# A change to a kernel

A Trainium2 kernel in Tile for eight cores. Each change is traced through the code before it is run; then its result is given, and at the end why.

## The inputs

From the reference program:

~~~python
kernel_name = 'mk_xattn_ffn_d1_seqx_r2_ea7b79'
~~~

The reference program's inputs, by name, type and shape, before any split over the cores:

~~~text
x: bfloat16 [32, 100, 512]
ctx_1024: bfloat16 [32, 722, 512]
L0_xattn_ln_g: bfloat16 [512]
L0_xattn_ln_b: bfloat16 [512]
L0_xattn_w_in: bfloat16 [1024, 512]
L0_xattn_wp_w1: bfloat16 [128, 256]
L0_xattn_wp_b1: bfloat16 [128]
L0_xattn_wp_ln_g: bfloat16 [128]
L0_xattn_wp_ln_b: bfloat16 [128]
L0_xattn_wp_w2: bfloat16 [3, 128]
L0_xattn_wp_b2: bfloat16 [3]
L0_xattn_w_out: bfloat16 [512, 1024]
L0_xattn_b_out: bfloat16 [512]
L0_ffn_W: bfloat16 [8, 512, 512]
L0_ffn_b: bfloat16 [8, 512]
L0_ffn_logits: bfloat16 [8]
L0_ffn_u: bfloat16 [8]
~~~

## The kernel

This version passes the check below.

~~~python
from contextlib import ExitStack
import concourse.bass as bass
import concourse.tile as tile
from concourse import mybir
from concourse.masks import make_identity
BF = mybir.dt.bfloat16
F32 = mybir.dt.float32
U32 = mybir.dt.uint32
AF = mybir.ActivationFunctionType
ALU = mybir.AluOpType
AX = mybir.AxisListType
NB, NQ, NM, D, H, HD = 4, 100, 722, 512, 8, 128
NT = 6
NQ_ALL, NM_ALL = 32 * NQ, 32 * NM
GROUPS = [list(range(8))]
EPS = 1e-5
def input_shard_spec():
    dim0 = (("core_a", "core_b", "hbm"), None, None)
    return {"x": dim0, "ctx_1024": dim0}
def kernel(tc, ins, outs):
    nc = tc.nc
    V, A, G, PE, SP = nc.vector, nc.scalar, nc.gpsimd, nc.tensor, nc.sync
    out = outs[0]
    rows = [min(128, NM - t * 128) for t in range(NT)]
    A.preload_act_table_set("natural_log_exp_and_others")
    with ExitStack() as st:
        cp = st.enter_context(tc.sbuf_pool(name="const", bufs=1))
        sm = st.enter_context(tc.sbuf_pool(name="small", bufs=4))
        kk = st.enter_context(tc.sbuf_pool(name="kk", bufs=2))
        c3 = st.enter_context(tc.sbuf_pool(name="ctxp", bufs=3))
        early = ExitStack()
        ep = early.enter_context(tc.sbuf_pool(name="early", bufs=1))
        wk = early.enter_context(tc.sbuf_pool(name="earlyw", bufs=2))
        kp = st.enter_context(tc.psum_pool(name="kp", bufs=3))
        tp = st.enter_context(tc.psum_pool(name="tp", bufs=2))
        mp = st.enter_context(tc.psum_pool(name="mp", bufs=3))
        st.enter_context(tc.manual_schedule(engines={mybir.EngineType.PE, mybir.EngineType.Pool, mybir.EngineType.DVE, mybir.EngineType.Activation}))
        xt = cp.tile([NQ + 1, NB, D], BF, name="xt")
        gb8 = cp.tile([8, 128], BF, name="gb8")
        ctx = [c3.tile([128, NT, D], BF, name=f"ctx{b}", tag="ctx") for b in range(NB)]
        win = ep.tile([128, H, D], BF, name="win")
        cin = ins["ctx_1024"]
        def load_ctx(b, lo, hi):
            t1 = min(hi, 5)
            SP.dma_start(
                out=ctx[b][:, lo:t1, :],
                in_=cin[b, lo * 128:t1 * 128, :].rearrange("(t p) d -> p t d", p=128),
            )
            if hi == 6:
                SP.dma_start(out=ctx[b][:rows[5], 5, :], in_=cin[b, 640:NM, :])
        wv = ins["L0_xattn_w_in"].rearrange("(h p) d -> p h d", p=128)
        A.dma_start(out=gb8[0:4, :], in_=ins["L0_xattn_ln_g"].rearrange("(k p) -> k p", p=128))
        A.dma_start(out=gb8[4:8, :], in_=ins["L0_xattn_ln_b"].rearrange("(k p) -> k p", p=128))
        load_ctx(0, 0, 3)
        SP.dma_start(out=win[:, 0:4, :], in_=wv[:, 0:4, :])
        SP.dma_start(out=win[:, 4:8, :], in_=wv[:, 4:8, :])
        load_ctx(0, 3, 6)
        SP.dma_start(out=xt[:NQ], in_=ins["x"].rearrange("b n d -> n b d"))
        uu = cp.tile([1, 8], BF, name="uu")
        lg = cp.tile([1, 8], BF, name="lg")
        A.dma_start(out=uu[:], in_=ins["L0_ffn_u"][:].unsqueeze(0))
        A.dma_start(out=lg[:], in_=ins["L0_ffn_logits"][:].unsqueeze(0))
        load_ctx(1, 0, 6)
        load_ctx(2, 0, 6)
        for b in range(NB):
            SP.dma_start(out=xt[NQ:NQ + 1, b, :], in_=ins["L0_xattn_b_out"][:].unsqueeze(0))
        w1n = cp.tile([128, 2, HD], BF, name="w1n")
        SP.dma_start(out=w1n[:], in_=ins["L0_xattn_wp_w1"].rearrange("j (c d) -> j c d", c=2))
        vecs = {}
        for nm, key in (("b1", "L0_xattn_wp_b1"), ("lng", "L0_xattn_wp_ln_g"), ("lnb", "L0_xattn_wp_ln_b")):
            vecs[nm] = cp.tile([8, HD], BF, name=nm)
            SP.dma_start(out=vecs[nm][:], in_=ins[key][:].partition_broadcast(8))
        w2 = cp.tile([8, 3, HD], BF, name="w2")
        SP.dma_start(out=w2[:], in_=ins["L0_xattn_wp_w2"][:, :].partition_broadcast(8))
        b2 = cp.tile([8, 3], BF, name="b2")
        SP.dma_start(out=b2[:], in_=ins["L0_xattn_wp_b2"][:].partition_broadcast(8))
        load_ctx(3, 0, 6)
        ident = cp.tile([128, 128], BF, name="ident")
        make_identity(nc, ident[:])
        epsc = cp.tile([128, 1], F32, name="epsc")
        G.memset(epsc[:], EPS)
        pay = cp.tile([128, 12], F32, name="pay")
        G.memset(pay[:], 0.0)
        ones8 = cp.tile([8, 128], F32, name="ones8")
        G.memset(ones8[:], 1.0)
        idx1 = cp.tile([128, NQ], BF, name="idx1")
        G.affine_select(out=idx1[:], in_=ident[:, :NQ], compare_op=ALU.not_equal, fill=1.0, base=-NQ,
                        pattern=[[0, NQ]], channel_multiplier=1)
        row1 = cp.tile([128, NQ], BF, name="row1")
        G.memset(row1[:], 0.0)
        G.memset(row1[0:1, :], 1.0)
        fb = cp.tile([128, D], BF, name="fb")
        G.memset(fb[:], 0.0)
        Rd = cp.tile([128, NB, H, NQ], BF, name="Rd")
        G.memset(Rd[:], 0.0)
        sT = [cp.tile([128, 128], BF, name=f"sT{i}") for i in range(4)]
        for i in range(4):
            G.memset(sT[i][:], 0.0)
        identf = cp.tile([128, 128], F32, name="identf")
        V.tensor_copy(identf[:], ident[:])
        offd = cp.tile([128, 128], F32, name="offd")
        V.tensor_scalar(offd[:], ident[:], -1.0, 1.0, ALU.mult, ALU.add)
        gbc = cp.tile([128, 8], F32, name="gbc")
        WT = cp.tile([128, 4, H * HD], BF, name="WT")
        cT = [cp.tile([128, 4, NM], BF, name=f"cT{b}", tag="cT", bufs=3) for b in range(NB)]
        cacc = cp.tile([128, 4, NB, 2], F32, name="cacc")
        QT = cp.tile([128, H, NB, NQ], BF, name="QT")
        qr = cp.tile([8, NB, NQ], BF, name="qr")
        Mb = [cp.tile([128, H, HD + 2], BF, name=f"Mb{b}") for b in range(NB)]
        woT = cp.tile([128, H, D], BF, name="woT")
        w1T = cp.tile([128, 2, HD], BF, name="w1T")
        wf = cp.tile([128, 4, D], BF, name="wf")
        cf = cp.tile([128, 8], F32, name="cf")
        prv = cp.tile([12, 8, 128], F32, name="prv")
        xq = ep.tile([NQ, NB, D], BF, name="xq")
        xqT = ep.tile([128, 4, NB * NQ], BF, name="xqT")
        qc = ep.tile([NQ, NB, H, HD], BF, name="qc")
        cs = ep.tile([128, H, HD], BF, name="cs")
        crv = ep.tile([128, 8, HD], BF, name="crv")
        mvc = [cp.tile([128, NT, 2], F32, name=f"mvc{b}") for b in range(NB)]
        for b in range(NB):
            G.memset(mvc[b][:], 1.0)
        S = {}
        def one(shape, nm, dt=F32):
            return sm.tile(shape, dt, name=nm, bufs=1)
        def rs_act(r, v, P=128):
            A.activation(r, v, AF.Ln, bias=epsc[:P])
            A.activation(r, r, AF.Exp, scale=-0.5)
        def hs_dve(key, bn, P, n):
            n2, t1, t2 = (one([128, n], f"{nm}{key}")[:P] for nm in ("hn", "ht", "hr"))
            mean, m2 = bn[:, :, 1], bn[:, :, 2]
            V.tensor_tensor(n2, mean, mean, ALU.mult)
            V.scalar_tensor_tensor(n2, n2, float(HD), m2, ALU.mult, ALU.add)
            V.tensor_scalar(t1, m2, 1.0 / 127.0, 1.0, ALU.mult, ALU.add)
            V.reciprocal(t1, t1)
            V.tensor_scalar(t2, m2, 1.0 / 127.0, 1.0, ALU.mult, ALU.min)
            V.scalar_tensor_tensor(t2, t2, 2.0, t1, ALU.mult, ALU.mult)
            S["hs", key] = n2, t2
        def hs_act(key):
            n2, _ = S["hs", key]
            A.activation(n2, n2, AF.Ln)
            A.activation(n2, n2, AF.Exp, scale=-0.5)
        def gb_stage():
            gbp = tp.tile([128, 8], BF, name="gbp", tag="tr")
            PE.transpose(gbp[:], gb8[:], ident[0:8, 0:8])
            V.tensor_copy(gbc[:], gbp[:])
        def w_stage(hf, k0, ev):
            ps = tp.tile([128, 2, 512], BF, name="wtp", tag="tr")
            for k in (k0, k0 + 1):
                for h in range(4):
                    PE.transpose(ps[:, k - k0, h * HD:(h + 1) * HD], win[:, hf * 4 + h, k * 128:(k + 1) * 128], ident[:])
            ev(WT[:, k0:k0 + 2, hf * 512:(hf + 1) * 512], ps[:])
        def ln_s(b, t):
            if t == 0:
                S["mv", b] = mvc[b]
            p = rows[t]
            bn = sm.tile([128, 6], F32, name="bnc")
            V.bn_stats(bn[:p], ctx[b][:p, t, :])
            V.bn_aggr(S["mv", b][:p, t, :], bn[:p])
        def ln_r(b, g):
            r = one([128, 3], f"rc{b}{g}")
            rs_act(r[:], S["mv", b][:, 3 * g:3 * g + 3, 1])
            S["r", b, g] = r
        def ln_n(b, g, engines):
            r = S["r", b, g]
            nm = one([128, 3], f"nmc{b}{g}")
            V.scalar_tensor_tensor(nm[:], S["mv", b][:, 3 * g:3 * g + 3, 0], -1.0, r[:], ALU.mult, ALU.mult)
            for j in range(3):
                t = 3 * g + j
                p = rows[t]
                c = ctx[b][:p, t, :]
                if engines[j] is A:
                    A.activation(c, c, AF.Identity, bias=nm[:p, j:j + 1], scale=r[:p, j:j + 1])
                else:
                    engines[j].tensor_scalar(c, c, r[:p, j:j + 1], nm[:p, j:j + 1], ALU.mult, ALU.add)
        def c_T(b, g):
            ts = range(3 * g, 3 * g + 3)
            n = sum(rows[t] for t in ts)
            for k0 in (0, 2):
                ps = tp.tile([128, 2, 384], BF, name="ctp", tag="tr")
                for k in (k0, k0 + 1):
                    for t in ts:
                        p, j = rows[t], t - 3 * g
                        PE.transpose(ps[:, k - k0, j * 128:j * 128 + p], ctx[b][:p, t, k * 128:(k + 1) * 128], ident[:p, :p])
                for k in (k0, k0 + 1):
                    A.activation(cT[b][:, k, g * 384:g * 384 + n], ps[:, k - k0, :n], AF.Identity,
                                 bias=gbc[:, 4 + k:5 + k], scale=gbc[:, k:k + 1], accum_out=cacc[:, k, b, g:g + 1])
        def x_1():
            mv = one([NQ, NB, 2], "mvx")
            for b in range(NB):
                bn = sm.tile([NQ, 6], F32, name="bnx")
                V.bn_stats(bn[:], xt[:NQ, b, :])
                V.bn_aggr(mv[:, b, :], bn[:])
            S["mvx"] = mv
        def x_2():
            r1 = one([NQ, NB], "r1")
            rs_act(r1[:], S["mvx"][:, :, 1], NQ)
            vv = one([NQ, NB], "vv")
            V.tensor_tensor(vv[:], r1[:], r1[:], ALU.mult)
            V.tensor_tensor(vv[:], vv[:], S["mvx"][:, :, 1], ALU.mult)
            S["r1"], S["vv"] = r1, vv
        def x_3():
            r2 = one([NQ, NB], "r2")
            rs_act(r2[:], S["vv"][:], NQ)
            V.tensor_tensor(r2[:], r2[:], S["r1"][:], ALU.mult)
            nmx = one([NQ, NB], "nmx")
            V.scalar_tensor_tensor(nmx[:], S["mvx"][:, :, 0], -1.0, r2[:], ALU.mult, ALU.mult)
            for b in range(NB):
                V.tensor_scalar(xq[:, b, :], xt[:NQ, b, :], r2[:, b:b + 1], nmx[:, b:b + 1], ALU.mult, ALU.add)
        def x_T():
            for k in range(4):
                ps = tp.tile([128, NB * NQ], BF, name="xtp", tag="tr")
                for b in range(NB):
                    PE.transpose(ps[:, b * NQ:(b + 1) * NQ], xq[:, b, k * 128:(k + 1) * 128], ident[:NQ, :NQ])
                A.activation(xqT[:, k, :], ps[:], AF.Identity, bias=gbc[:, 4 + k:5 + k], scale=gbc[:, k:k + 1],
                             accum_out=pay[:, k:k + 1])
        def proj(lhs, p, dst, bn, now, between=None):
            for hf in range(2):
                if hf and between:
                    between()
                ps = kp.tile([128, 512], F32, name="kps", tag="kps")
                for k in range(4):
                    PE.matmul(ps[:p], lhs[:, k, :], WT[:, k, hf * 512:(hf + 1) * 512], start=k == 0, stop=k == 3)
                A.copy(dst[:, hf * 4:hf * 4 + 4, :], ps[:p].rearrange("p (h d) -> p h d", h=4))
                if now:
                    f_stats(dst, bn, hf * 4, hf * 4 + 4)
        def f_stats(dst, bn, lo=0, hi=H):
            for h in range(lo, hi, 2):
                V.bn_stats(bn[:, h:h + 2, :].rearrange("p h s -> p (h s)"), dst[:, h:h + 2, :].rearrange("p h d -> p d h"))
        def q_proj(b):
            qb = wk.tile([NQ, H, HD], BF, name="qb", bufs=4)
            bn = wk.tile([NQ, H, 3], F32, name="bnq", bufs=4)
            proj(xqT[:, :, b * NQ:(b + 1) * NQ], NQ, qb[:], bn[:], False)
            S["q", b] = qb, bn
        def q_stats(b):
            qb, bn = S["q", b]
            f_stats(qb, bn)
            hs_dve(f"q{b}", bn[:], NQ, H)
        def q_cen(b):
            qb, bn = S["q", b]
            G.tensor_tensor(qc[:, b], qb[:], bn[:, :, 1:2].to_broadcast([NQ, H, HD]), ALU.subtract)
        def q_hat(b):
            qb, _ = S["q", b]
            r, ratio = S["hs", f"q{b}"]
            qh = wk.tile([NQ, H, HD], BF, name="qh")
            V.tensor_tensor(qh[:], qb[:], r.unsqueeze(2).to_broadcast([NQ, H, HD]), ALU.mult)
            rb = wk.tile([NQ, H], BF, name="qrb")
            V.tensor_copy(rb[:], ratio)
            S["qh", b] = qh, rb
        def q_tr(b):
            qh, rb = S["qh", b]
            ps = tp.tile([128, 9 * NQ], BF, name="qtp", tag="tr")
            for h in range(H):
                PE.transpose(ps[:, h * NQ:(h + 1) * NQ], qh[:, h, :], ident[:NQ, :NQ])
            PE.transpose(ps[:8, H * NQ:], rb[:], ident[:NQ, :NQ])
            A.copy(QT[:, :, b, :], ps[:, :H * NQ].rearrange("p (h n) -> p h n", h=H))
            V.tensor_copy(qr[:, b, :], ps[:8, H * NQ:])
        def q_diag():
            for h in range(H):
                SP.dma_start(out=Rd[h:h + 1, :, h, :], in_=qr[h:h + 1])
        def corr(hf):
            ps = mp.tile([128, 4, HD], F32, name="csp", tag="mps")
            for j in range(4):
                h = hf * 4 + j
                for b in range(NB):
                    PE.matmul(ps[:, j, :], qc[:, b, h, :], qc[:, b, h, :], start=b == 0, stop=b == NB - 1)
            A.copy(cs[:, hf * 4:hf * 4 + 4, :], ps[:])
        def corr_swap():
            with tc.collective(replica_groups=GROUPS, shared_outs=[crv[:]], sems=1) as cc:
                inc = cc.remote_dma_broadcast_einops(crv[:], cs[:], remote_sem=cc.sems[0], rearrange="R p S f -> S p R f")
                cc.wait_inc(cc.sems[0], inc, acquire=[crv[:]])
        def corr_score():
            cr = one([128, HD], "cr")
            V.tensor_reduce(cr[:], crv[:].rearrange("p r f -> p f r"), AX.X, ALU.add)
            V.tensor_tensor(cr[:], cr[:], offd[:], ALU.mult)
            junk = one([128, HD], "crj")
            V.scalar_tensor_tensor(junk[:], cr[:], 1.0, cr[:], ALU.mult, ALU.mult, accum_out=pay[:, 8:9])
        def pay_sums():
            V.tensor_reduce(pay[:, 4:8], cacc[:].rearrange("p k b g -> p k (b g)"), AX.X, ALU.add)
        def share_sums():
            ps = mp.tile([12, 128], F32, name="ptp", tag="mps")
            PE.transpose(ps[:], pay[:], identf[:])
            payT = one([12, 128], "payT")
            V.tensor_copy(payT[:], ps[:])
            with tc.collective(replica_groups=GROUPS, shared_outs=[prv[:]], sems=1) as cc:
                inc = cc.remote_dma_broadcast_einops(prv[:], payT[:], remote_sem=cc.sems[0], repeat="R c p -> S c R p")
                cc.wait_inc(cc.sems[0], inc, acquire=[prv[:]])
        def k_tile(b, t, between=None):
            if t == 0:
                Kb = kk.tile([128, NT, H, HD], BF, name="Kb")
                Kh = kk.tile([128, NT, H, HD + 2], BF, name="Kh")
                bn = kk.tile([128, NT, H, 3], F32, name="bnk")
                V.memset(bn[:, NT - 1], 1.0)
                S["k", b] = Kb, Kh, bn
            Kb, Kh, bn = S["k", b]
            p = rows[t]
            proj(cT[b][:, :, t * 128:t * 128 + p], p, Kb[:p, t], bn[:p, t], 6 * b + t > 20, between)
        def k_stats(b, t):
            Kb, _, bn = S["k", b]
            f_stats(Kb[:rows[t], t], bn[:rows[t], t])
        def k_hs(b, lo, hi):
            bn = S["k", b][2]
            key = f"k{b}{lo}"
            hs_dve(key, bn[:, lo:hi].rearrange("p t h s -> p (t h) s"), 128, (hi - lo) * H)
            for u in range(lo, hi):
                S["kg", b, u] = key, u - lo
        def k_hat(b, t, E=None):
            E = E or G
            Kb, Kh, _ = S["k", b]
            key, j = S["kg", b, t]
            r, ratio = S["hs", key]
            p = rows[t]
            E.tensor_tensor(Kh[:p, t, :, 0:HD], Kb[:p, t], r[:p, j * H:(j + 1) * H].unsqueeze(2).to_broadcast([p, H, HD]), ALU.mult)
            E.tensor_copy(Kh[:p, t, :, HD:HD + 1], ratio[:p, j * H:(j + 1) * H].unsqueeze(2))
        def m_stage(b, i):
            Kb, Kh, _ = S["k", b]
            h0 = 3 * i
            n = min(3, H - h0)
            ps = mp.tile([128, 3, HD + 1], F32, name="mps", tag="mps")
            for j in range(n):
                for t in range(NT):
                    p = rows[t]
                    PE.matmul(ps[:, j, :], Kb[:p, t, h0 + j, :], Kh[:p, t, h0 + j, 0:HD + 1], start=t == 0, stop=t == NT - 1)
            A.copy(Mb[b][:, h0:h0 + n, 0:HD + 1], ps[:, :n, :])
        mlast = []
        def m_last(lo, hi):
            b = NB - 1
            Kb, Kh, _ = S["k", b]
            if lo == 0:
                for i in range(3):
                    mlast.append(mp.tile([128, 3, HD + 1], F32, name="mpl", tag="mps"))
            for h in range(H):
                for t in range(lo, hi):
                    p = rows[t]
                    PE.matmul(mlast[h // 3][:, h % 3, :], Kb[:p, t, h, :], Kh[:p, t, h, 0:HD + 1],
                              start=t == 0 and h % 3 == 0, stop=t == NT - 1 and h in (2, 5, 7))
            if hi == NT:
                for i in range(3):
                    n = min(3, H - 3 * i)
                    ev = V.tensor_copy if i == 1 else A.copy
                    ev(Mb[b][:, 3 * i:3 * i + n, 0:HD + 1], mlast[i][:, :n, :])
        def ffn_1():
            gm = one([1, 8], "gm")
            A.activation(gm[:], uu[:], AF.Ln)
            V.tensor_scalar(gm[:], gm[:], -1.0, 1e-18, ALU.mult, ALU.max)
            S["gm"] = gm
        def ffn_2():
            gm = S["gm"]
            A.activation(gm[:], gm[:], AF.Ln)
            V.scalar_tensor_tensor(gm[:], gm[:], -1.0, lg[:], ALU.mult, ALU.add)
            mx = one([1, 8], "mx")
            V.max(mx[:], gm[:])
            mi = one([1, 8], "mi", U32)
            V.max_index(mi[:], mx[:], gm[:])
            idx = SP.value_load(mi[0:1, 0:1], min_val=0, max_val=7)
            SP.dma_start(out=wf[:], in_=ins["L0_ffn_W"][bass.ds(idx, 1), :, :].rearrange("o (k p) e -> p (o k) e", p=128))
            SP.dma_start(out=fb[0:1, :], in_=ins["L0_ffn_b"][bass.ds(idx, 1), :])
        won = []
        def load_won(i):
            w = c3.tile([128, NT, D], BF, name=f"won{i}", tag="ctx")
            won.append(w[:, 0:4, :])
            SP.dma_start(out=w[:, 0:4, :], in_=ins["L0_xattn_w_out"].rearrange("(c p) e -> p c e", p=128)[:, :, i * D:(i + 1) * D])
        def wo_stage(h):
            ps = tp.tile([128, 2, D], BF, name="wop", tag="tr")
            for j in range(2):
                for c in range(4):
                    PE.transpose(ps[:, j, c * 128:(c + 1) * 128], won[h // 4][:, c, (h % 4 + j) * 128:(h % 4 + j + 1) * 128], ident[:])
            A.copy(woT[:, h:h + 2, :], ps[:])
        def w1_stage():
            ps = tp.tile([128, 2, HD], BF, name="w1p", tag="tr")
            for c in range(2):
                PE.transpose(ps[:, c, :], w1n[:, c, :], ident[:])
            V.tensor_copy(w1T[:], ps[:])
        def co_1():
            ps = mp.tile([128, 12], F32, name="gsp", tag="mps")
            for r in range(8):
                PE.matmul(ps[:], prv[:, r, :], identf[:12, :12], start=r == 0, stop=r == 7)
            gs = one([128, 8], "gs")
            V.tensor_scalar(gs[:, 0:4], ps[:, 0:4], 1.0 / NQ_ALL, None, ALU.mult)
            V.tensor_scalar(gs[:, 4:8], ps[:, 4:8], 1.0 / NM_ALL, None, ALU.mult)
            ghl = one([128, 2, 8], "ghl", BF)
            V.tensor_copy(ghl[:, 0, :], gs[:])
            V.tensor_tensor(ghl[:, 1, :], gs[:], ghl[:, 0, :], ALU.subtract)
            S["g"] = ghl
            red = one([12, 8], "red")
            V.tensor_reduce(red[:], prv[:], AX.X, ALU.add)
            S["red"] = red
        def co_2():
            gv = S["g"][:].rearrange("p i (s k) -> p k i s", s=2)
            ps = mp.tile([128, H, 2, 2], F32, name="gps", tag="mps")
            for h in range(H):
                for k in range(4):
                    PE.matmul(ps[:, h], WT[:, k, h * HD:(h + 1) * HD], gv[:, k], start=k == 0, stop=k == 3)
            fsb = one([128, H, 2, 2], "fsb")
            V.tensor_copy(fsb[:], ps[:])
            ft = one([128, 2, H], "ft")
            V.tensor_tensor(ft[:].rearrange("p s h -> p h s"), fsb[:, :, 0, :], fsb[:, :, 1, :], ALU.add)
            fhl = one([128, 2, 2, H], "fhl", BF)
            V.tensor_copy(fhl[:, 0], ft[:])
            V.tensor_tensor(fhl[:, 1], ft[:], fhl[:, 0], ALU.subtract)
            S["f"] = fhl
            ps = mp.tile([8, 1], F32, name="dps", tag="mps")
            PE.matmul(ps[:], S["red"][:], identf[:12, 8:9], start=True, stop=True)
            dc = one([8, 1], "dc")
            V.tensor_scalar(dc[:], ps[:], 2.0 ** -60, None, ALU.max)
            S["dc"] = dc
        def co_3():
            fhl, dc = S["f"], S["dc"]
            A.activation(dc[:], dc[:], AF.Ln)
            A.activation(dc[:], dc[:], AF.Exp, scale=0.5)
            A.activation(dc[:], dc[:], AF.Exp, scale=-5.0 / (NQ_ALL * HD * HD))
            ps = mp.tile([128, HD], F32, name="h1p", tag="mps")
            n = 0
            for i in range(2):
                for s in range(2):
                    PE.matmul(ps[:H, :], fhl[:, i, s, :], w1T[:, s, :], start=n == 0, stop=n == 3)
                    n += 1
            h1 = one([8, HD], "h1")
            V.tensor_tensor(h1[:], ps[:H, :], vecs["b1"][:], ALU.add)
            bn = one([8, 6], "bn8")
            mv = one([8, 2], "mv8")
            V.bn_stats(bn[:], h1[:])
            V.bn_aggr(mv[:], bn[:])
            S["h1"], S["mv8"] = h1, mv
        def co_4():
            h1, mv = S["h1"], S["mv8"]
            r8 = one([8, 1], "r8")
            rs_act(r8[:], mv[:, 1:2], 8)
            V.tensor_scalar(h1[:], h1[:], mv[:, 0:1], r8[:], ALU.subtract, ALU.mult)
            V.tensor_tensor(h1[:], h1[:], vecs["lng"][:], ALU.mult)
            V.tensor_tensor(h1[:], h1[:], vecs["lnb"][:], ALU.add)
            V.tensor_scalar(h1[:], h1[:], 0.0, None, ALU.max)
            lo = one([8, 3, HD], "lo")
            V.tensor_tensor(lo[:], w2[:], h1[:].unsqueeze(1).to_broadcast([8, 3, HD]), ALU.mult)
            l3 = one([8, 3], "l3")
            V.tensor_reduce(l3[:], lo[:], AX.X, ALU.add)
            V.tensor_tensor(l3[:], l3[:], b2[:], ALU.add)
            m3 = one([8, 1], "m3")
            V.tensor_reduce(m3[:], l3[:], AX.X, ALU.max)
            V.tensor_scalar(l3[:], l3[:], m3[:], None, ALU.subtract)
            S["l3"] = l3
        def co_5():
            l3 = S["l3"]
            s3 = one([8, 1], "s3")
            A.activation(l3[:], l3[:], AF.Exp, accum_out=s3[:])
            V.reciprocal(s3[:], s3[:])
            V.tensor_scalar(l3[:], l3[:], s3[:], None, ALU.mult)
            ca = one([8, 1], "ca")
            V.scalar_tensor_tensor(ca[:], l3[:, 1:2], S["dc"][:], l3[:, 0:1], ALU.mult, ALU.add)
            dg = one([8, 8], "dg")
            V.tensor_scalar(dg[:], identf[:8, :8], ca[:], None, ALU.mult)
            S["dg"], S["ww"] = dg, l3[:, 2:3]
        def co_6():
            ps = mp.tile([128, 8], F32, name="cfp", tag="mps")
            PE.matmul(ps[:], ones8[:], S["dg"][:], start=True, stop=True)
            V.tensor_copy(cf[:], ps[:])
            for h in range(H):
                if h % 2:
                    A.activation(QT[:, h], QT[:, h], AF.Copy, scale=cf[:, h:h + 1])
                else:
                    V.tensor_scalar(QT[:, h], QT[:, h], cf[:, h:h + 1], None, ALU.mult)
        def o_s(b):
            ps = tp.tile([8, 128], BF, name="stp", tag="tr")
            PE.transpose(ps[:], Mb[b][:, :, HD], ident[:])
            V.tensor_scalar(sT[b][:8], ps[:], S["ww"], None, ALU.mult)
        def o_mix(b):
            oT = lp.tile([128, H, NQ], BF, name="oT")
            for hf in range(2):
                ps = tp.tile([128, 4, NQ], F32, name="ops", tag="tr")
                for j in range(4):
                    h = hf * 4 + j
                    PE.matmul(ps[:, j, :], Mb[b][:, h, 0:HD], QT[:, h, b, :], start=True, stop=False)
                    PE.matmul(ps[:, j, :], sT[b][:], Rd[:, b, h, :], start=False, stop=True)
                ev = V.tensor_copy if hf else A.copy
                ev(oT[:, hf * 4:hf * 4 + 4, :], ps[:])
            S["oT", b] = oT
        def o_x(b):
            ps = kp.tile([128, D], F32, name="yps", tag="kps")
            PE.matmul(ps[:NQ], idx1[:NQ + 1], xt[:, b, :], start=True, stop=False)
            S["y", b] = ps
        def o_proj(b):
            oT, ps = S["oT", b], S["y", b]
            for h in range(H):
                PE.matmul(ps[:NQ], oT[:, h, :], woT[:, h, :], start=False, stop=h == H - 1)
            bn = sm.tile([NQ, 6], F32, name="bnf")
            mv = sm.tile([NQ, 2], F32, name="mvf")
            V.bn_stats(bn[:], ps[:NQ])
            V.bn_aggr(mv[:], bn[:])
            r = sm.tile([NQ, 1], F32, name="rf")
            rs_act(r[:], mv[:, 1:2], NQ)
            x1 = lp.tile([NQ, D], F32, name="x1")
            A.copy(x1[:], ps[:NQ])
            xh = lp.tile([NQ, D], BF, name="xh")
            V.tensor_scalar(xh[:], ps[:NQ], mv[:, 0:1], r[:], ALU.subtract, ALU.mult)
            S["xh", b], S["x1", b] = xh, x1
        def o_T(b):
            xh = S["xh", b]
            ps = tp.tile([128, 4, NQ], BF, name="ftp", tag="tr")
            for k in range(4):
                PE.transpose(ps[:, k, :], xh[:, k * 128:(k + 1) * 128], ident[:NQ, :NQ])
            fT = lp.tile([128, 4, NQ], BF, name="fT")
            A.copy(fT[:], ps[:])
            S["fT", b] = fT
        def o_ffn(b, cc):
            fT, x1 = S["fT", b], S["x1", b]
            ps = kp.tile([128, D], F32, name="fps", tag="kps")
            PE.matmul(ps[:NQ], row1[:], fb[:], start=True, stop=False)
            for k in range(4):
                PE.matmul(ps[:NQ], fT[:, k, :], wf[:, k, :], start=False, stop=k == 3)
            fin = lp.tile([NQ, D], BF, name="fin")
            V.tensor_tensor(fin[:], ps[:NQ], x1[:], ALU.add)
            inc = cc.remote_dma_broadcast_einops(every[b][:], fin[:], remote_sem=cc.sems[b], repeat="R p f -> S p R f")
            cc.wait_inc(cc.sems[b], inc, acquire=[every[b][:]])
            SP.dma_start(out=out.rearrange("(r b) p f -> b p r f", b=NB)[b], in_=every[b][:])
        def open_late():
            early.close()
            p = st.enter_context(tc.sbuf_pool(name="late", bufs=2, reuse_waits="tile"))
            return p, [p.tile([NQ, 8, D], BF, name=f"every{b}", tag="every", bufs=NB) for b in range(NB)]
        gb_stage()
        for t in range(3):
            ln_s(0, t)
        ln_r(0, 0)
        w_stage(0, 0, V.tensor_copy)
        ln_n(0, 0, (A, V, G))
        w_stage(0, 2, A.copy)
        c_T(0, 0)
        w_stage(1, 0, V.tensor_copy)
        w_stage(1, 2, V.tensor_copy)
        for t in range(3, 6):
            ln_s(0, t)
        ln_r(0, 1)
        ln_n(0, 1, (V, G, G))
        ln_at = {2: [6], 3: [7, 8], 4: [9, 10], 5: [11], 6: [12, 13], 7: [14, 15], 8: [16, 17], 9: [18, 19], 10: [20, 21],
                 11: [22, 23]}
        steps = {}
        def at(n, f, *a):
            steps.setdefault(n, []).append((f, a))
        def run(n):
            for f, a in steps.pop(n, ()):
                f(*a)
        at(-0.5, x_1)
        at(0, x_2)
        at(1, x_3)
        at(1, c_T, 0, 1)
        at(0, ffn_1)
        at(1, ffn_2)
        at(3, x_T)
        for b in range(NB):
            at(4 + b, q_proj, b)
            at(4.5 + b, q_stats, b)
            at(5 + b, q_cen, b)
            at(11, hs_act, f"q{b}")
            at(12 + b, q_hat, b)
            at(13 + b, q_tr, b)
        for n, ms in ln_at.items():
            for m in ms:
                b, t = m // 6, m % 6
                at(n - 0.8, ln_s, b, t)
                if m % 3 == 2:
                    at(n, ln_r, b, t // 3)
                    at(n + 0.5, ln_n, b, t // 3, (A, V, G))
                    at(n + 1.5, c_T, b, t // 3)
        for n in range(21):
            at(n + 0.5, k_stats, n // 6, n % 6)
        for b in range(NB):
            for lo, hi in ((0, 3), (3, 6)) if b < 3 else ((0, 3), (3, 5), (5, 6)):
                n = 6 * b + hi - 1 + (0.5 if b < 3 or lo == 0 else 0)
                at(n, k_hs, b, lo, hi)
                at(n + 0.5, hs_act, f"k{b}{lo}")
                if b < 3 or lo == 0:
                    for u in range(lo, hi):
                        at(n + 0.5 + (u - lo) * (1 if b < 3 else 0.5), k_hat, b, u)
        for b, n in ((0, 11), (1, 16)):
            at(n, m_stage, b, 0)
            at(n, m_stage, b, 1)
            at(n + (b > 0), m_stage, b, 2)
        at(8, load_won, 0)
        at(11, load_won, 1)
        at(9, corr, 0)
        at(9, corr, 1)
        at(9, corr_swap)
        at(11, w1_stage)
        at(12, corr_score)
        at(12.5, pay_sums)
        at(13, share_sums)
        at(14, wo_stage, 0)
        at(15, wo_stage, 2)
        at(17, q_diag)
        at(17, wo_stage, 4)
        at(18, wo_stage, 6)
        at(15, co_1)
        at(15.5, co_2)
        at(16.5, co_3)
        at(16.5, co_4)
        at(18, co_5)
        at(19, co_6)
        at(20, o_s, 0)
        at(20, o_s, 1)
        at(20, o_mix, 0)
        at(21, m_stage, 2, 0)
        at(21, m_stage, 2, 1)
        at(21, o_x, 0)
        at(21, o_proj, 0)
        at(22, m_stage, 2, 2)
        at(22, o_mix, 1)
        at(22, o_T, 0)
        at(22.5, o_s, 2)
        lp = every = None
        for n in range(24):
            run(n - 0.8)
            k_tile(n // 6, n % 6, lambda: run(n - 0.5))
            run(n)
            if n == 17:
                lp, every = open_late()
        rest = {}
        for n in sorted(steps):
            for f, a in steps[n]:
                rest.setdefault(f.__name__, []).append((f, a))
        print(rest)
        k_hat(3, 3)
        k_hat(3, 4, V)
        hs_act("k35")
        m_last(0, 3)
        k_hat(3, 5, V)
        o_x(1)
        o_proj(1)
        with tc.collective(replica_groups=GROUPS, shared_outs=[e[:] for e in every], sems=NB) as cc:
            o_ffn(0, cc)
            m_last(3, 5)
            o_mix(2)
            m_last(5, 6)
            o_T(1)
            o_x(2)
            o_proj(2)
            o_s(3)
            o_ffn(1, cc)
            o_mix(3)
            o_T(2)
            o_x(3)
            o_proj(3)
            o_ffn(2, cc)
            o_T(3)
            o_ffn(3, cc)
~~~

## The check

Each version is built for the chip and then run in the instruction-level simulator with its race detector on. The run must end, and the outputs must be finite and agree with the reference within bounds. A version can fail by a data race, a semaphore race, a deadlock, NaN or inf, wrong values, a read of memory that it has not written, or a refusal by the build. The simulator fills memory that was never written with NaN and refuses most reads of bytes that still belong to an earlier tile. Tile gives a tile its slot at its first write; tiles of one tag take their slots in the order in which the code first writes them, while other ready work may be reordered; a deadlock over slots is found when the kernel is built.

## Change 1, to the kernel above

~~~diff
--- before.py
+++ after.py
@@ -173,10 +173,10 @@
                     A.activation(c, c, AF.Identity, bias=nm[:p, j:j + 1], scale=r[:p, j:j + 1])
                 else:
                     engines[j].tensor_scalar(c, c, r[:p, j:j + 1], nm[:p, j:j + 1], ALU.mult, ALU.add)
-        def c_T(b, g):
+        def c_T(b, g, ks=(0, 2)):
             ts = range(3 * g, 3 * g + 3)
             n = sum(rows[t] for t in ts)
-            for k0 in (0, 2):
+            for k0 in ks:
                 ps = tp.tile([128, 2, 384], BF, name="ctp", tag="tr")
                 for k in (k0, k0 + 1):
                     for t in ts:
@@ -517,15 +517,15 @@
             p = st.enter_context(tc.sbuf_pool(name="late", bufs=2, reuse_waits="tile"))
             return p, [p.tile([NQ, 8, D], BF, name=f"every{b}", tag="every", bufs=NB) for b in range(NB)]
         gb_stage()
+        w_stage(0, 0, A.copy)
+        w_stage(0, 2, A.copy)
         for t in range(3):
             ln_s(0, t)
         ln_r(0, 0)
-        w_stage(0, 0, V.tensor_copy)
         ln_n(0, 0, (A, V, G))
-        w_stage(0, 2, A.copy)
-        c_T(0, 0)
         w_stage(1, 0, V.tensor_copy)
         w_stage(1, 2, V.tensor_copy)
+        c_T(0, 0)
         for t in range(3, 6):
             ln_s(0, t)
         ln_r(0, 1)
@@ -559,7 +559,8 @@
                 if m % 3 == 2:
                     at(n, ln_r, b, t // 3)
                     at(n + 0.5, ln_n, b, t // 3, (A, V, G))
-                    at(n + 1.5, c_T, b, t // 3)
+                    at(n + 1.5, c_T, b, t // 3, (0,))
+                    at(n + 2, c_T, b, t // 3, (2,))
         for n in range(21):
             at(n + 0.5, k_stats, n // 6, n % 6)
         for b in range(NB):
@@ -581,7 +582,7 @@
         at(9, corr_swap)
         at(11, w1_stage)
         at(12, corr_score)
-        at(12.5, pay_sums)
+        at(13, pay_sums)
         at(13, share_sums)
         at(14, wo_stage, 0)
         at(15, wo_stage, 2)
~~~

### Trace

1. Hunks in order.
 - `c_T` gains `ks=(0, 2)` and loops `for k0 in ks`. It touches PSUM tag `tr` (2 slots), `cT[b]` and `cacc`.
 - In the prologue, `w_stage(0, 0, ...)` and `w_stage(0, 2, ...)` move ahead of the `ln_s` loop, and the former switches to `A.copy`. `c_T(0, 0)` moves behind both `w_stage(1, ...)` calls. These touch `win`, `WT` and `tr`.
 - Each `c_T` scheduled in the `ln_at` loop becomes a `(0,)` call at n+1.5 and a `(2,)` call at n+2.
 - `pay_sums` moves from 12.5 to 13. It touches `cacc` and `pay[:, 4:8]`.

2. Does every half still execute? The driver calls `run(n - 0.8)`, `run(n - 0.5)` inside `k_tile`, and `run(n)`. Key n+1.5 equals (n+2)-0.5 and n+2 is an integer, both exact in binary. The triggers m%3==2 are m=8 (n=3), 11 (5), 14 (7), 17 (8), 20 (10) and 23 (11). The pairs are 4.5/5, 6.5/7, 8.5/9, 9.5/10, 11.5/12 and 12.5/13. All are below 24, so no half is left behind in `steps`.

3. Are k columns 2 and 3 written before a projection reads them? `proj` reads `lhs[:, k, :]` for k 0..3.
 - First trip: batch 1 group 0 finishes in `run(5)`; `k_tile(1, 0)` is n=6. That is the tightest case, and it still precedes. Group 1 finishes at 7; `k_tile(1, 3)` is n=9.
 - Middle: batch 2 finishes at 9 and 10; its readers start at 12 and 15.
 - Last: batch 3 finishes at 12 and 13; its readers start at 18 and 21.
 - Batch 0 keeps the default `ks`, with `c_T(0, 1)` in `run(1)` ahead of n=3. Every column has its writer earlier in the code.

4. Does the later half disturb slot reuse? Tag `cT` has 3 slots, so `cT3` takes the slot of `cT0`. Its first write is at 11.5, while `cT0` is last read by `k_tile(0, 5)` at n=5. Tag `ctx` also has 3: `won0` follows `ctx1`, last read at 7 with `load_won(0)` at 8. `won1` follows `ctx2`, last read at 10 with `load_won(1)` at 11. `ctx3` still waits only on `c_T(0, 1)`. The release precedes the new writer for `cT3`, `won0` and `won1`, and the `ctx3` load is on SP, which `manual_schedule` does not order, so no slot cycle arises.

5. `cacc` is complete when? `pay_sums` reads all k, b and g. The last accumulations are `c_T(3, 1, (2,))` at 13, which writes `cacc[:, 2:4, 3, 1:2]`. Under key 13 the list holds `q_hat(1)` and `q_tr(0)` from the q loop, then that `c_T` from the ln loop, then `pay_sums`, then `share_sums`. Lists keep append order, and `at(13, pay_sums)` stands right above `at(13, share_sums)`. Had `pay_sums` stayed at 12.5 it would have missed those columns; the move covers this. `corr_score` filled `pay[:, 8:9]` at 12 and `x_T` filled columns 0:4 at 3.

6. The prologue and slots of `tr`. The order is now gbp, w00, w02, w10, w12, then two `ctp` tiles. gbp is freed by `V.tensor_copy(gbc...)`, the first Vector instruction of that stretch; w00 and w02 are freed by Scalar copies that stand ahead of `ln_r`. On Scalar: two copies, `rs_act`, the Identity for tile 0, then the `c_T` evacuations. On Vector: gbc, statistics, nm, tile 1, two WT copies. Scalar's `rs_act` waits for Vector's statistics, which need only the ctx DMA and the `G.memset` of `mvc`. Vector's nm waits for `rs_act`, behind copies that need only `win` and `ident`. No wait points to a later instruction, so the four ordered queues cannot close a cycle.

7. Sources and legality. `win[:, 0:4]` comes from the SP load issued before this code, and `ident` from `make_identity`. `A.copy` reads BF16 PSUM and writes BF16 SBUF; the Trainium skill's PSUM page allows ScalarE reads of any dtype at element alignment. `c_T(0, 0)` still comes after `ln_n(0, 0, ...)` and before `k_tile(0, 0)`. `WT` is fully written before that tile too, as two hf by two k0 blocks.

8. PSUM sharing. Each half of `c_T` has its own `ps`, 2×384×2 = 1536 bytes, one bank. Transposes into it never accumulate, and the PSUM page says nothing accumulating is lost by that. Pools remain 3+2+3 = 8 banks. Between the halves, `k_tile` uses `kps`, a different bank, so its open accumulation is untouched.

9. Weighing: no fault was found. The riskiest new access is the `pay_sums` read of `cacc` columns 2 and 3 for batch 3, closed by the append order under key 13. Next is `k_tile(1, 0)`, closed by `run(5)` preceding n=6. The forecast is a pass with unchanged arithmetic.

Verdict before the run: it passes the check (chance of passing: 93 in 100).

### Result

The version passed the check.

## Why change 1 passed

A near version read memory that it had not written, or went out of bounds:

~~~text
concourse.bass_interp.WorkerFailure: Worker process crashed during simulation: 3 (exit code 1), 4 (exit code 1), 5 (exit code 1), 6 (exit code 1), 7 (exit code 1), 8 (exit code 1)
Worker 3 raised RuntimeError: Attempt to read data for sbuf tensor cacc_205 (id: 41) accessed memory that's partially uninitialized
(The other workers' errors are in this exception's `raised`, and on stderr.)
~~~

From that version to this one:

~~~diff
--- before.py
+++ after.py
@@ -583,5 +583,5 @@
         at(11, w1_stage)
         at(12, corr_score)
-        at(12.5, pay_sums)
+        at(13, pay_sums)
         at(13, share_sums)
         at(14, wo_stage, 0)
~~~

The easiest place to break is the reduction of `cacc`. `pay_sums` reads every k, batch and group in `cacc[:].rearrange("p k b g -> p k (b g)")`. For batch 3, group 1, the split puts `c_T` with `(0,)` at 12.5 and with `(2,)` at 13, because the last `ln_r` key is n=11.

The line that keeps it right is `at(13, pay_sums)`. The `ln_at` loop appends `c_T(3, 1, (2,))` to key 13, behind `q_tr(0)` and `q_hat(1)` from the q loop. `pay_sums` is appended later, directly before `share_sums`, and `run` plays the list in that order. This comes from the code: a read must stand after the write in the traced order.

The near version differs only in `at(12.5, pay_sums)`. There `run(12.5)` executes inside `k_tile` of n=13, after columns 0 and 1 of that batch and group and before `run(13)`. So `cacc[:, 2:4, 3, 1]` has no earlier writer. The message names `cacc_205` as "partially uninitialized". It names no instruction, but the single differing line makes `pay_sums` the reader.

On a chip. No chip run of this version is shown, and a pass in the simulator leaves that open.

The trace in hindsight. Step 5 decided it: it predicted that 12.5 would miss the columns, and the near run agrees. Its list for key 13 is incomplete: `k_hat(1, 4)`, appended in the loop with `k_hs`, stands between that `c_T` and `pay_sums`. It does not touch `cacc`, so the conclusion holds.

Step 6 is false in "copies that need only `win` and `ident`". The gbp transpose stands first on TensorE, and w02 takes gbp's slot of the two in `tr`, so the `gb8` DMAs and the `gbc` copy are needed too. No cycle follows.

Step 8 is false in "its open accumulation is untouched". `between()` runs after the first group's `stop=k == 3` and before the second group starts, so no `kps` group is open at either half of `c_T`.

The keys, 1536 bytes and 8 banks recount correctly. The pass settles the `tr` slot doubt of step 6 for the build. No step rested on left-out lines.

To carry over. When a scheduled producer is split and one half moves to a later key, recompute the key of its last call and check that each reader of the whole buffer has a later key or, within an equal key, is appended after that call.
